# A change to a kernel

A Trainium2 kernel in raw Bass. Each change is traced through the code before it is run; then its result is given, and at the end why.

## The inputs

The reference program's inputs, by name, type and shape:

~~~text
x: float32 [8, 256, 512]
ctx_512: float32 [8, 256, 128]
L0_ffn_w_gate: float32 [2048, 512]
L0_ffn_w_up: float32 [2048, 512]
L0_ffn_w_down: float32 [512, 2048]
~~~

## The kernel

This version passes the check below. Parts that the changes do not touch are left out, as marked.

~~~python
from contextlib import ExitStack
import numpy as np
import concourse.bass as bass
from concourse import mybir
F32, BF16, F8, U32 = mybir.dt.float32, mybir.dt.bfloat16, mybir.dt.float8e4, mybir.dt.uint32
ALU, ACT, AX = mybir.AluOpType, mybir.ActivationFunctionType, mybir.AxisListType
P = 128
B, S, E = 8, 256, 512
NC = S // P
CTX = 128
D = 16
H, KV = E // D, CTX // D
G = H // KV
HH = H // 2
I = 2048
EC, IC = E // P, I // P
IB = 512
NB = I // IB
Q_TERMS, K_TERMS = (0, 0, 0, 1, 1, 2), (0, 1, 2, 0, 1, 0)
KROWS = D * len(Q_TERMS)
MROWS = KROWS + 3
QW = E + CTX
Q_GROUPS = ((0, 2), (2, 4), (4, 5))
BLK = 32
EPS = 1e-5
EXPONENT = 0x7F800000
MAG = 2.0 ** 22
LAG_STATS = -16
STATS_AHEAD, SOONER = 2, 4
LAG_LN = -15
LAG_QT = -14
LAG_LOW = -3
LAG_HIGH = 2
LAG_NEG = 4
LAG_M = 4
LAG_EXP = 6
LAG_PV = LAG_EXP + 1
LAG_OT = (LAG_EXP + 5, LAG_EXP + 9)
LAG_LN2 = LAG_EXP + 10
LAG_HT = LAG_LN2 + 2
LAG_FFN = LAG_LN2 + 3
LAG_DOWN = LAG_FFN + 2
STEPS = B * KV
DELAYS = (6, 5)
FIRST = LAG_STATS + DELAYS[0]
LAST = STEPS + LAG_DOWN + 2
LONE = STEPS + LAG_EXP
NORM = {"y": 0, "max": 0, "y8": 1, "yq": 1, "h": 2}
LATE_NORM = ({"y": LONE + 2, "max": LONE + 2, "y8": LONE + 2, "yq": LONE + 3, "h": LONE + 4},
             {"y": LONE + 4, "max": LONE + 5, "y8": LONE + 5, "yq": LONE + 6, "h": LONE + 7})
W_STEPS = range(FIRST, FIRST + 24)
LATE = 2
DOWN_SCALE = -32.0
def build(nc, x, ctx, w_gate, w_up, w_down, out):
    stack = ExitStack()
    with stack:
        def sb(name, shape, dt):
            return stack.enter_context(nc.sbuf_tensor(name, shape, dt))
        def ps(name, shape, dt=F32):
            return stack.enter_context(nc.psum_tensor(name, shape, dt))
        def sem(name):
            return stack.enter_context(nc.semaphore(name))
        wT = sb("wT", [P, 3, EC * I], BF16)
        xr = sb("xr", [P, B, NC, E], F32)
        qT = [sb(f"qT{i}", [MROWS, H, S], BF16) for i in range(2)]
        kT = [sb(f"kT{i}", [MROWS, KV, S], BF16) for i in range(3)]
        pt = [sb(f"pt{i}", [P, NC, G * S], F32) for i in range(2)]
        oT = sb("oT", [P, KV, S], F32)
        va = sb("va", [P, 4, NC, KV, 32], F32)
        qc = sb("qc", [P, NC, QW], F32)
        qTs = sb("qTs", [P, 3, QW // P, S], BF16)
        ident = sb("ident", [P, P], BF16)
        identf = sb("identf", [P, P], F32)
        minus = sb("minus", [P, P], BF16)
        neghalf = sb("neghalf", [P, NC], F32)
        stats = sb("stats", [P, NC, 6], F32)
        meanvar = sb("meanvar", [P, NC, 2], F32)
        veps = sb("veps", [P, NC], F32)
        rstd = sb("rstd", [P, NC], F32)
        shift = sb("shift", [P, NC], F32)
        nm = sb("nm", [P, 2, NC, H], F32)
        nres = sb("nres", [P, NC, HH], F32)
        ns = sb("ns", [P, NC, 3, HH], BF16)
        mT = sb("mT", [3 * HH, S], BF16)
        rden = sb("rden", [P, 16], F32)
        att = sb("att", [P, 2, 16, D], F32)
        res = sb("res", [P, E], F32)
        stats2 = sb("stats2", [P, NC, 6], F32)
        meanvar2 = sb("meanvar2", [P, NC, 2], F32)
        veps2 = sb("veps2", [P, NC], F32)
        rstd2 = sb("rstd2", [P, NC], F32)
        shift2 = sb("shift2", [P, NC], F32)
        ffn = sb("ffn", [P, 6144], F32)
        NBK = E // BLK
        y_max, y_exp, y_inv = (sb(n, [P, NBK], F32) for n in ("y_max", "y_exp", "y_inv"))
        u_max, u_inv = (sb(n, [P, IB // BLK], F32) for n in ("u_max", "u_inv"))
        u_exp = [sb(f"u_exp{i}", [P, IB // BLK], F32) for i in range(2)]
        def part(first, words, dt):
            v = ffn[:, first:first + words]
            return v if dt == F32 else v.bitcast(dt)
        y = part(4608, E, F32)
        th = part(512, IB, F32)
        gth = part(1536, IB, F32)
        u = [part(first, IB, F32) for first in (2048, 0)]
        u8, u8c, y8, y8c = (part(first, 128, F8) for first in (2816, 2944, 5120, 5248))
        uq, yq = (part(first, 256, BF16) for first in (3328, 5376))
        hT = part(5632, 512, BF16).rearrange("p (t c i) -> p t c i", t=2, c=EC)
        uT = part(4096, 512, BF16).rearrange("p (t c i) -> p t c i", t=2, c=IB // P)
        CH = 1024
        NCHUNK = 3 * I * E // (P * CH)
        WPER = NCHUNK // 3
        WB = CH // BLK
        wy = [part(CH * i, CH, F32) for i in range(2)]
        wsum = part(2 * CH, CH, F32)
        wq = [part(3 * CH + CH // 2 * i, CH // 2, BF16) for i in range(3)]
        late_x = xr[:, B - LATE:B].rearrange("p b c e -> p (b c e)")
        wnat = [late_x[:, CH * i:CH * i + CH] for i in range(2)] + [sb("wspare", [P, CH], F32)[:, :]]
        winv = [sb(f"winv{i}", [P, WB], F32) for i in range(2)]
        wexp = [sb(f"wexp{i}", [P, WB], F32) for i in range(3)]
        wmax = sb("wmax", [P, WB], F32)
        scores_ps = [ps(f"scores{i}", [P, 2 * S]) for i in range(3)]
        gate_ps = ps("gate_ps", [P, IB])
        up_ps = ps("up_ps", [P, IB])
        abank = ps("abank", [P, 512])
        wabs = ps("wabs", [P, CH])
        down_ps, obank = wabs[:, 0:E], wabs[:, 512:768]
        abank_bf = abank[:, :].bitcast(BF16)
        fbank_bf, hbank_bf = wabs[:, 768:1024].bitcast(BF16), obank.bitcast(BF16)
        wbank = [gate_ps[:, :].bitcast(BF16), up_ps[:, :].bitcast(BF16)]
        q_scratch = nc.dram_tensor("q_scratch", [B, 3, QW, S], BF16).ap()
        x_loaded = [sem(f"x_loaded{b}") for b in range(B)]
        ctx_loaded = sem("ctx_loaded")
        id_zero = sem("id_zero")
        id_one = sem("id_one")
        idf_one = sem("idf_one")
        va_zero = sem("va_zero")
        va_one = sem("va_one")
        k_ones = sem("k_ones")
        half_set = sem("half_set")
        w_max = sem("w_max")
        w_exp = sem("w_exp")
        w_inv = sem("w_inv")
        w_norm = sem("w_norm")
        w_abs = sem("w_abs")
        w_sum = sem("w_sum")
        w_rounded = sem("w_rounded")
        w_clipped = sem("w_clipped")
        w_scaledback = sem("w_scaledback")
        w_transposed = sem("w_transposed")
        w_placed = sem("w_placed")
        ln_stats = sem("ln_stats")
        ln_aggr = sem("ln_aggr")
        ln_veps = sem("ln_veps")
        ln_rstd = sem("ln_rstd")
        ln_shift = sem("ln_shift")
        ln_done = sem("ln_done")
        q_one = sem("q_one")
        q_less_one = sem("q_less_one")
        q_two = sem("q_two")
        q_less_two = sem("q_less_two")
        minus_one = sem("minus_one")
        va_set = sem("va_set")
        q_transposed = sem("q_transposed")
        q_stored = sem("q_stored")
        qT_low = sem("qT_low")
        qT_high = sem("qT_high")
        smax_ready = sem("smax_ready")
        max_done = sem("max_done")
        n_one = sem("n_one")
        n_res = sem("n_res")
        n_two = sem("n_two")
        n_three = sem("n_three")
        m_transposed = sem("m_transposed")
        m_loaded = sem("m_loaded")
        sexp_ready = sem("sexp_ready")
        exp_done = sem("exp_done")
        pv_done = sem("pv_done")
        o_transposed = sem("o_transposed")
        den_done = sem("den_done")
        x1_done = sem("x1_done")
        l2_stats = sem("l2_stats")
        l2_aggr = sem("l2_aggr")
        l2_veps = sem("l2_veps")
        l2_rstd = sem("l2_rstd")
# ... lines 185 to 215 left out
        def chunk_source(n):
            w, k = weights[n // WPER], n % WPER
            if n < 2 * WPER:
                return w[k * 256:(k + 1) * 256, :].rearrange("(r p) h -> p r h", p=P)
            return w[k // 2 * P:k // 2 * P + P, k % 2 * CH:k % 2 * CH + CH].rearrange("p (r h) -> p r h", r=2)
        def stage(s, lag):
            k = s - lag
            return k if 0 <= k < STEPS else None
        def batch(s, lag):
            k = s - lag
            return k // KV if 0 <= k < STEPS and k % KV == 0 else None
        def early(s, lag):
            for b, delay in enumerate(DELAYS):
                if s == lag + KV * b + delay:
                    return b
            b = batch(s, lag)
            return None if b is None or b < len(DELAYS) else b
        def first_stats(s):
            b = early(s + STATS_AHEAD, LAG_STATS)
            if b is not None and b >= SOONER:
                return b
            b = early(s, LAG_STATS)
            return b if b is not None and b < SOONER else None
        def half_batch(s, lag):
            k = s - lag
            return k // 4 if 0 <= k < STEPS and k % 4 == 0 else None
        def q_group(s):
            for b in range(B):
                for group in range(3):
                    if b < len(DELAYS) and s == LAG_QT + KV * b + DELAYS[b] + group:
                        return 3 * b + group
                    if b >= len(DELAYS) and s == LAG_QT + KV * b + (0, 3, 4)[group]:
                        return 3 * b + group
            return None
        def tile(s, lag):
            k = s - lag
            return k // NB if 0 <= k < STEPS and k % NB == 0 else None
        def norm(s, phase):
            for c in range(NC):
                if s == LATE_NORM[c][phase]:
                    return NC * (B - 1) + c
            t = tile(s, LAG_LN2 + NORM[phase])
            return None if t is None or t >= NC * (B - 1) else t
        def second_stats(s):
            if s == LONE + 1:
                return B - 1
            b = batch(s, LAG_LN2)
            return None if b == B - 1 else b
        def chunk(s, lag):
            return W_STEPS.index(s - lag) if s - lag in W_STEPS else None
        def extra_uses(s):
# ... lines 267 to 282 left out
            return [None, None]
        def in_q(s):
            uses, g = extra_uses(s), stage(s, LAG_PV)
            return g is not None and uses[0] is not None and uses[0][0] == "q" and pv_early(g)
        def values_last(s):
            return in_q(s) or stage(s, 0) is None
        def pv_early(g):
            return g + LAG_PV <= W_STEPS[-1] + 2
# ... lines 291 to 307 left out
        EARLY = sum(use[0] == "pv" for use in a_order)
# ... lines 309 to 312 left out
        def _(sp):
            sp.dma_start(xr[:, 0], x[0].rearrange("(c p) e -> p c e", p=P)).then_inc(x_loaded[0], 16)
            sp.dma_start(qc[:, :, E:QW], ctx[0].rearrange("(c p) e -> p c e", p=P)).then_inc(ctx_loaded, 16)
            for s in range(FIRST, LAST):
                b = early(s, LAG_STATS + 1)
                if b is not None and b + 1 < B:
                    if b + 1 == B - LATE:
                        sp.wait_ge(w_norm, NCHUNK)
                        sp.wait_ge(w_max, NCHUNK)
                    sp.dma_start(xr[:, b + 1], x[b + 1].rearrange("(c p) e -> p c e", p=P)).then_inc(x_loaded[b + 1], 16)
                i = q_group(s - 1)
# ... lines 324 to 380 left out
            def blocks(t):
                return t.rearrange("p (n o) -> p n o", o=BLK)
            def spread(t):
                n = t.shape[-1]
                return t.rearrange("p (n o) -> p n o", o=1).broadcast_to([P, n, BLK])
            def scale_u(s):
                v = stage(s, LAG_FFN + 1)
                if v is not None:
                    pool.wait_ge(u_inved, v + 1)
                    pool.wait_ge(u8c_done, v)
                    gp.tensor_tensor(blocks(u8), blocks(u[v % 2]), spread(u_inv[:, :]), ALU.mult, saturate=False).then_inc(u8_done, 1)
            def scale_y(s):
                t = norm(s, "y8")
                if t is not None:
                    pool.wait_ge(y_inved, t + 1)
                    pool.wait_ge(y8c_done, t)
                    gp.tensor_tensor(blocks(y8), blocks(y), spread(y_inv[:, :]), ALU.mult, saturate=False).then_inc(y8_done, 1)
            def second_scale(s):
                b = second_stats(s)
                if b is not None:
                    pool.wait_ge(l2_aggr, NC * (b + 1))
                    gp.tensor_scalar(veps2[:, :], meanvar2[:, :, 1], EPS, None, ALU.add).then_inc(l2_veps, 1)
                    pool.wait_ge(l2_veps, b + 1)
                    pool.wait_ge(l2_done, NC * b)
                    gp.tensor_tensor(rstd2[:, :], veps2[:, :], neghalf[:, :], ALU.pow).then_inc(l2_rstd, 1)
                    pool.wait_ge(l2_rstd, b + 1)
                    for c in range(NC):
                        gp.tensor_scalar(shift2[:, c:c + 1], meanvar2[:, c, 0:1], -1.0, rstd2[:, c:c + 1], ALU.mult, ALU.mult).then_inc(l2_shift, 1)
            def restore_u(s):
                v = stage(s, LAG_FFN + 1)
                if v is not None:
                    pool.wait_ge(u8c_done, v + 1)
                    pool.wait_ge(u_transposed, v)
                    gp.tensor_tensor(blocks(uq), blocks(u8c), spread(u_exp[v % 2][:, :]), ALU.mult).then_inc(uq_done, 1)
            def restore_y(s):
                t = norm(s, "yq")
                if t is not None:
                    pool.wait_ge(y8c_done, t + 1)
                    pool.wait_ge(h_transposed, t)
                    gp.tensor_tensor(blocks(yq), blocks(y8c), spread(y_exp[:, :]), ALU.mult).then_inc(yq_done, 1)
            def add_down(v):
                if v is not None and v % NB == NB - 1 and v < STEPS - 1:
                    pool.wait_ge(down_copied, v // NB + 1)
                    xt = xr[:, v // NB // NC, v // NB % NC]
                    gp.tensor_tensor(xt, xt, res[:, :], ALU.add).then_inc(out_done, 1)
            def add_heads(use):
                if use and use[0] == "o":
                    i = use[1]
                    b, half, c = i // 4, i // 2 % 2, i % 2
                    pool.wait_ge(abank_read, a_read["o", i])
                    xh = xr[:, b, c, half * 256:half * 256 + 256]
                    gp.tensor_tensor(xh, xh, att[:, c].rearrange("p h d -> p (h d)"), ALU.add).then_inc(x1_done, 1)
# ... lines 433 to 459 left out
                restore_u(s)
                restore_y(s)
                add_down(stage(s, LAG_DOWN + 1))
                b = first_stats(s)
                if b is not None:
                    pool.wait_ge(ln_aggr, 2 * (b + 1))
                    gp.tensor_scalar(veps[:, :], meanvar[:, :, 1], EPS, None, ALU.add).then_inc(ln_veps, 1)
                    pool.wait_ge(ln_veps, b + 1)
                    pool.wait_ge(ln_done, 2 * b)
                    gp.tensor_tensor(rstd[:, :], veps[:, :], neghalf[:, :], ALU.pow).then_inc(ln_rstd, 1)
                    pool.wait_ge(ln_rstd, b + 1)
                    for c in range(NC):
                        gp.tensor_scalar(shift[:, c:c + 1], meanvar[:, c, 0:1], -1.0, rstd[:, c:c + 1], ALU.mult, ALU.mult).then_inc(ln_shift, 1)
                for use in extra_uses(s):
                    add_heads(use)
            for s in range(LONE, LAST):
                uses = extra_uses(s)
                scale_u(s)
                add_heads(uses[0])
                restore_u(s)
                add_heads(uses[1])
                restore_y(s)
                scale_y(s)
                second_scale(s)
                if s > LONE:
                    add_down(stage(s, LAG_DOWN + 2))
        @block.scalar
        def _(act):
            sc = nc.scalar
            wg = wT[:, :, :].rearrange("p w (c i) -> p w c i", c=EC)
            wd = wT[:, 2, :].rearrange("p (c o) -> p c o", c=IC)
            def load_weights(n):
                act.dma_start(wnat[n % 3].rearrange("p (r h) -> p r h", r=2), chunk_source(n)).then_inc(w_loaded[n % 3], 16)
            def exps(s, n):
                g = stage(s, LAG_EXP)
                if g is None:
                    return
                if n == 0 and g >= 2:
                    act.wait_ge(pv_done, g - 1)
                tc, hp = n // 2, n % 2
                act.wait_ge(sexp_ready, 4 * g + n + 1)
                sc.activation(pt[g % 2][:, tc, hp * 512:hp * 512 + 512], s_bank["exp", 4 * g + n][:, :], ACT.Exp,
                              scale=float(D) ** -0.5).then_inc(exp_done, 1)
            def q_term(use, term):
                if not use or use[0] != "q":
                    return
                b, (first, last) = use[1] // 3, Q_GROUPS[use[1] % 3]
                if term == 0 and first == 0:
                    act.wait_ge(q_stored, 16 * b)
                act.wait_ge((q_transposed, q_less_one, q_less_two)[term], use[1] + 1)
                sc.activation(qTs[:, term, first:last, :].rearrange("p q s -> p (q s)"), abank[:, 0:(last - first) * S],
                              ACT.Copy).then_inc((q_one, q_two, abank_read)[term], 1)
                if term == 2 and last == QW // P and b + 1 < B:
                    act.wait_ge(q_transposed, 3 * (b + 1))
                    act.wait_ge(va_set, NC * (b + 1))
                    act.dma_start(qc[:, :, E:QW], ctx[b + 1].rearrange("(c p) e -> p c e", p=P)).then_inc(ctx_loaded, 16)
            def attended(s):
                g = stage(s, LAG_PV)
                if g is not None:
                    act.wait_ge(pv_done, g + 1)
                    if g >= KV:
                        act.wait_ge(o_transposed, 4 * (g // KV - 1) + 2 * (g % KV // 4) + 2)
                    if pv_early(g):
                        sc.activation(oT[:, g % KV, :], abank[:, 0:S], ACT.Copy).then_inc(abank_read, 1)
                    else:
                        sc.activation(oT[:, g % KV, :], obank, ACT.Copy).then_inc(o_copied, 1)
            def extra(use):
                if use and use[0] == "m":
                    act.wait_ge(m_transposed, use[1] + 1)
                    act.wait_ge(m_loaded, 48 * use[1])
                    sc.activation(mT[:, :], abank_bf[0:3 * HH, 0:S], ACT.Copy).then_inc(abank_read, 1)
            def copy_down(s):
                v = stage(s, LAG_DOWN + 1)
                if v is not None and v % NB == NB - 1 and v < STEPS - 1:
                    act.wait_ge(down_done, v + 1)
                    act.wait_ge(out_done, v // NB)
                    sc.activation(res[:, :], down_ps, ACT.Copy, scale=DOWN_SCALE).then_inc(down_copied, 1)
            def tanh_gate(s):
                v = stage(s, LAG_FFN)
                if v is not None:
                    act.wait_ge(gate_ready, v + 1)
                    act.wait_ge(gth_done, v)
                    sc.activation(th, gate_ps[:, :], ACT.Tanh, scale=-2.0).then_inc(th_done, 1)
            def silu_gate(s):
                v = stage(s, LAG_FFN)
                if v is not None:
                    act.wait_ge(gate_ready, v + 1)
                    act.wait_ge(gth_done, v)
                    act.wait_ge(u_done, v - 1)
                    sc.activation((gth, th)[v % 2], gate_ps[:, :], ACT.Silu, scale=-4.0).then_inc(gth_done, 1)
            def copy_u(s):
                v = stage(s, LAG_DOWN)
                if v is not None:
                    act.wait_ge(u_transposed, v + 1)
                    if norm(s, "h") is not None:
                        act.wait_ge(h_transposed, norm(s, "h") + 1)
                    if v >= 2:
                        act.wait_ge(down_done, v - 1)
                    sc.activation(uT[:, v % 2].rearrange("p c i -> p (c i)"), fbank_bf[:, 0:IB], ACT.Copy).then_inc(fbank_read, 1)
            def copy_h(s):
                t = norm(s, "h")
                if t is not None:
                    act.wait_ge(h_transposed, t + 1)
                    if t >= 2:
                        act.wait_ge(up_ready, NB * (t - 1))
                    sc.activation(hT[:, t % 2].rearrange("p c i -> p (c i)"), hbank_bf[:, 0:E], ACT.Copy).then_inc(fbank_read, 1)
            def normalise(s):
                t = norm(s, "y")
                if t is not None:
                    act.wait_ge(l2_shift, t + 1)
                    act.wait_ge(y8_done, t)
                    sc.activation(y, xr[:, t // NC, t % NC], ACT.Identity, bias=shift2[:, t % NC:t % NC + 1],
                                  scale=rstd2[:, t % NC:t % NC + 1]).then_inc(l2_done, 1)
            for n in range(3):
                load_weights(n)
            act.wait_ge(id_one, 1)
            for i in range(3):
                sc.activation(kT[i][KROWS:MROWS, :, :].rearrange("p h s -> p (h s)"),
                              ident[KROWS:MROWS, 0:1].broadcast_to([MROWS - KROWS, KV * S]),
                              ACT.Copy, scale=0.0, bias=1.0).then_inc(k_ones, 1)
            for s in range(FIRST, LONE):
                uses = extra_uses(s)
                n = chunk(s, 1)
                if n is not None:
                    act.wait_ge(w_norm, n + 1)
                    if n >= 1:
                        act.wait_ge(w_rounded, n)
                    sc.activation(wabs[:, :], wy[n % 2], ACT.Abs, scale=MAG).then_inc(w_abs, 1)
                    if n + 3 < NCHUNK:
                        act.wait_ge(w_max, n + 1)
                        load_weights(n + 3)
                exps(s, 0)
                copy_down(s)
                tanh_gate(s)
                extra(uses[0])
                q_term(uses[0], 0)
                exps(s, 1)
                copy_u(s)
                copy_h(s)
                q_term(uses[0], 1)
                exps(s, 2)
                if in_q(s):
                    q_term(uses[0], 2)
                if not values_last(s):
                    attended(s)
                n = chunk(s, 4)
                if n is not None:
                    w, k = n // WPER, n % WPER
                    act.wait_ge(w_transposed, n + 1)
                    if w < 2:
                        sc.activation(wg[:, w, :, k * 256:k * 256 + 256].rearrange("p c (r i) -> p r c i", r=2),
                                      wbank[n % 2].rearrange("p (r c i) -> p r c i", r=2, c=EC), ACT.Copy).then_inc(w_placed, 1)
                    else:
                        sc.activation(wd[:, k % 2 * 8:k % 2 * 8 + 8, k // 2 * P:k // 2 * P + P],
                                      wbank[n % 2].rearrange("p (c i) -> p c i", c=8), ACT.Copy).then_inc(w_placed, 1)
                exps(s, 3)
                m_copy = half_batch(s, LAG_M) is not None and uses[0] is None
                if m_copy:
                    extra(uses[1])
                if values_last(s) and not in_q(s):
                    attended(s)
                normalise(s)
                if in_q(s):
                    attended(s)
                else:
                    q_term(uses[0], 2)
                if not m_copy:
                    extra(uses[1])
                b = early(s, LAG_LN)
                if b is not None:
                    act.wait_ge(ln_shift, 2 * (b + 1))
                    act.wait_ge(q_transposed, 3 * b)
                    for c in range(NC):
                        sc.activation(qc[:, c, 0:E], xr[:, b, c], ACT.Identity, bias=shift[:, c:c + 1],
                                      scale=rstd[:, c:c + 1]).then_inc(ln_done, 1)
                    act.wait_ge(ctx_loaded, 16 * (b + 1))
                    act.wait_ge(va_one, 1)
                    if b >= 4:
                        act.wait_ge(pv_done, KV * (b - 3))
                    for c in range(NC):
                        sc.activation(va[:, b % 4, c, :, 0:D], qc[:, c, E:QW].rearrange("p (h d) -> p h d", d=D),
                                      ACT.Copy).then_inc(va_set, 1)
            for s in range(LONE, LAST):
                attended(s)
                silu_gate(s)
                copy_h(s)
                copy_u(s)
                copy_down(s)
                normalise(s)
        @block.vector
        def _(dve):
            ve = nc.vector
            def block_max(out_, in_):
                return ve.tensor_reduce(out_, in_.rearrange("p (n o) -> p n o", o=BLK), AX.X, ALU.max,
                                        apply_absolute_value=True)
            def exponent(out_, in_):
                return ve.tensor_scalar(out_.bitcast(U32), in_.bitcast(U32), EXPONENT, None, ALU.bitwise_and)
            def inverse(out_, in_, power):
                return ve.tensor_scalar(out_.bitcast(U32), in_.bitcast(U32), -1.0, float((254 - power) << 23),
                                        ALU.mult, ALU.add)
            def row_max(s, n):
                g = stage(s, 0)
                if g is None:
                    return
                b, hp, c = g // KV, n // 2, n % 2
                if n == 0 and g % 4 == 0 and b >= 2:
                    dve.wait_ge(n_res, 2 * (b - 2) + g % KV // 4 + 1)
                dve.wait_ge(smax_ready, 4 * g + n + 1)
                h = G * (g % KV) + 2 * hp
                scores = s_bank["max", 4 * g + n][:, :].rearrange("p (h s) -> p h s", h=2)
                ve.tensor_reduce(nm[:, b % 2, c, h:h + 2], scores, AX.X, ALU.max, negate=True).then_inc(max_done, 1)
            def normalise_heads(use):
                if not use or use[0] != "o":
                    return
                i = use[1]
                ot = abank[:, :].rearrange("p (h d) -> p h d", d=32)
                dve.wait_ge(o_transposed, i + 1)
                ve.reciprocal(rden[:, :], ot[:, :, D]).then_inc(den_done, 1)
                dve.wait_ge(den_done, i + 1)
                if i >= 2:
                    dve.wait_ge(x1_done, i - 1)
                ve.tensor_tensor(att[:, i % 2], ot[:, :, 0:D],
                                 rden[:, :].rearrange("p (h o) -> p h o", o=1).broadcast_to([P, 16, D]),
                                 ALU.mult).then_inc(abank_read, 1)
            def weights_max(s):
                n = chunk(s, 0)
                if n is not None:
                    dve.wait_ge(w_loaded[n % 3], 16 * (n // 3 + 1))
                    block_max(wmax[:, :], wnat[n % 3]).then_inc(w_max, 1)
            def weights_exponent(s):
                n = chunk(s, 0)
                if n is not None:
                    dve.wait_ge(w_max, n + 1)
                    if n >= 3:
                        dve.wait_ge(w_scaledback, n - 2)
                    exponent(wexp[n % 3][:, :], wmax[:, :]).then_inc(w_exp, 1)
            def weights_inverse(s):
                n = chunk(s, 0)
                if n is not None:
                    dve.wait_ge(w_exp, n + 1)
                    if n >= 2:
                        dve.wait_ge(w_norm, n - 1)
                    inverse(winv[n % 2][:, :], wexp[n % 3][:, :], -2).then_inc(w_inv, 1)
            def weights_add(s):
                n = chunk(s, 1)
                if n is not None:
                    dve.wait_ge(w_abs, n + 1)
                    if n >= 1:
                        dve.wait_ge(w_rounded, n)
                    ve.scalar_tensor_tensor(wsum, wabs[:, :], 1.5 * MAG, wy[n % 2], ALU.max, ALU.add).then_inc(w_sum, 1)
            def weights_round(s):
                n = chunk(s, 1)
                if n is not None:
                    dve.wait_ge(w_sum, n + 1)
                    if n >= 3:
                        dve.wait_ge(w_transposed, n - 2)
                    ve.scalar_tensor_tensor(wq[n % 3], wabs[:, :], 1.5 * MAG, wsum, ALU.max, ALU.subtract).then_inc(w_rounded, 1)
            def weights_clip(s):
                n = chunk(s, 2)
                if n is not None:
                    dve.wait_ge(w_rounded, n + 1)
                    ve.tensor_scalar(wq[n % 3], wq[n % 3], 6.0, -6.0, ALU.min, ALU.max).then_inc(w_clipped, 1)
            def clip_u(s):
                v = stage(s, LAG_FFN + 1)
                if v is not None:
                    dve.wait_ge(u8_done, v + 1)
                    dve.wait_ge(uq_done, v)
                    ve.tensor_scalar(u8c, u8, 7.5 / 64, -7.5 / 64, ALU.min, ALU.max, saturate=False).then_inc(u8c_done, 1)
            late_max, late_exp = scores_ps[0][:, 0:IB // BLK], scores_ps[0][:, IB // BLK:2 * IB // BLK]
            def max_u(s):
                vb = stage(s, LAG_FFN + 1)
                if vb is not None:
                    dve.wait_ge(u_done, vb + 1)
                    block_max(late_max if s >= LONE else u_max[:, :], u[vb % 2]).then_inc(u_maxed, 1)
            def exponent_u(s):
                vb = stage(s, LAG_FFN + 1)
                if vb is not None:
                    dve.wait_ge(u_maxed, vb + 1)
                    if vb >= 2:
                        dve.wait_ge(uq_done, vb - 1)
                    exponent(u_exp[vb % 2][:, :], u_max[:, :]).then_inc(u_exped, 1)
            def scales_u(s):
                vb = stage(s, LAG_FFN + 1)
                if vb is not None:
                    dve.wait_ge(u_maxed, vb + 1)
                    exponent(late_exp, late_max).then_inc(u_exped, 1)
                    dve.wait_ge(u_exped, vb + 1)
                    dve.wait_ge(u8_done, vb)
                    inverse(u_inv[:, :], late_exp, 4).then_inc(u_inved, 1)
                    dve.wait_ge(uq_done, vb - 1)
                    exponent(u_exp[vb % 2][:, :], late_max).then_inc(u_kept, 1)
            def inverse_u(s):
                vb = stage(s, LAG_FFN + 1)
                if vb is not None:
                    dve.wait_ge(u_exped, vb + 1)
                    dve.wait_ge(u8_done, vb)
                    inverse(u_inv[:, :], u_exp[vb % 2][:, :], 4).then_inc(u_inved, 1)
            def second_stats_rows(s):
                bs = second_stats(s)
                if bs is not None:
                    dve.wait_ge(x1_done, 4 * bs + 4)
                    dve.wait_ge(l2_aggr, NC * bs)
                    for c in range(NC):
                        ve.bn_stats(stats2[:, c], xr[:, bs, c]).then_inc(l2_stats, 1)
            def second_aggregate(s):
                bs = second_stats(s)
                if bs is not None:
                    dve.wait_ge(l2_veps, bs)
                    dve.wait_ge(l2_shift, NC * bs)
                    for c in range(NC):
                        dve.wait_ge(l2_stats, NC * bs + c + 1)
                        ve.bn_aggr(meanvar2[:, c], stats2[:, c]).then_inc(l2_aggr, 1)
            def multiply_gate(s):
                vg = stage(s, LAG_FFN)
                if vg is not None:
                    dve.wait_ge(th_done, vg + 1)
                    dve.wait_ge(u_done, vg)
                    ve.scalar_tensor_tensor(gth, th, 1.0, gate_ps[:, :], ALU.add, ALU.mult).then_inc(gth_done, 1)
            def multiply_up(s):
                vg = stage(s, LAG_FFN)
                if vg is not None:
                    dve.wait_ge(up_ready, vg + 1)
                    dve.wait_ge(gth_done, vg + 1)
                    if vg >= 2:
                        dve.wait_ge(u8_done, vg - 1)
                        dve.wait_ge(u_maxed, vg - 1)
                    ve.tensor_tensor(u[vg % 2], gth, up_ps[:, :], ALU.mult).then_inc(u_done, 1)
            def multiply_silu(s):
                vg = stage(s, LAG_FFN)
                if vg is not None:
                    dve.wait_ge(up_ready, vg + 1)
                    dve.wait_ge(gth_done, vg + 1)
                    dve.wait_ge(u8_done, vg - 1)
                    dve.wait_ge(u_maxed, vg - 1)
                    ve.scalar_tensor_tensor(u[vg % 2], (gth, th)[vg % 2], -0.5, up_ps[:, :], ALU.mult, ALU.mult).then_inc(u_done, 1)
            def clip_y(s):
                t1 = norm(s, "yq")
                if t1 is not None:
                    dve.wait_ge(y8_done, t1 + 1)
                    dve.wait_ge(yq_done, t1)
                    ve.tensor_scalar(y8c, y8, 7.5 / 64, -7.5 / 64, ALU.min, ALU.max, saturate=False).then_inc(y8c_done, 1)
# ... lines 801 to 845 left out
                    for c in range(NC):
                        dve.wait_ge(ln_stats, 2 * b + c + 1)
                        dve.wait_ge(ln_veps, b)
                        dve.wait_ge(ln_done, 2 * b)
                        ve.bn_aggr(meanvar[:, c], stats[:, c]).then_inc(ln_aggr, 1)
                if t is not None:
                    dve.wait_ge(y_exped, t + 1)
                    inverse(y_inv[:, :], y_exp[:, :], 4).then_inc(y_inved, 1)
            dve.wait_ge(exp_done, 4 * STEPS)
            for s in range(LONE, LAST):
                uses = extra_uses(s)
                v = stage(s, LAG_DOWN + 1)
                if v == STEPS - 1:
                    dve.wait_ge(down_done, v + 1)
                    ve.scalar_tensor_tensor(xr[:, v // NB // NC, v // NB % NC], down_ps, DOWN_SCALE,
                                            xr[:, v // NB // NC, v // NB % NC], ALU.mult, ALU.add).then_inc(out_done, 1)
                max_u(s)
                normalise_heads(uses[0])
                scales_u(s)
                clip_y(s)
                multiply_silu(s)
                normalise_heads(uses[1])
                clip_u(s)
                second_stats_rows(s)
                second_aggregate(s)
                t = norm(s, "max")
                if t is not None:
                    dve.wait_ge(l2_done, t + 1)
                    block_max(y_max[:, :], y).then_inc(y_maxed, 1)
                    dve.wait_ge(y_maxed, t + 1)
                    dve.wait_ge(yq_done, t)
                    exponent(y_exp[:, :], y_max[:, :]).then_inc(y_exped, 1)
                    dve.wait_ge(y_exped, t + 1)
                    inverse(y_inv[:, :], y_exp[:, :], 4).then_inc(y_inved, 1)
        @block.tensor
        def _(pe):
            te = nc.tensor
            pe.wait_ge(id_one, 1)
            pe.wait_ge(idf_one, 1)
            def max_scores(s, n):
                g = stage(s, 0)
                if g is None:
                    return
                b, kv, hp, c = g // KV, g % KV, n // 2, n % 2
                if n == 0 and kv == 0:
                    pe.wait_ge(qT_low, 192 * (b + 1))
                if n == 0 and kv == 4:
                    pe.wait_ge(qT_high, 96 * (b + 1))
                kind, before = s_before["max", 4 * g + n] or (None, 0)
                if kind == "max":
                    pe.wait_ge(max_done, before + 1)
                if kind == "exp":
                    pe.wait_ge(exp_done, before + 1)
                for j in range(2):
                    last = te.matmul(s_bank["max", 4 * g + n][:, j * S:j * S + S], qT[b % 2][0:KROWS, G * kv + 2 * hp + j, c * P:c * P + P],
                                     kT[b % 3][0:KROWS, kv, :], start=True, stop=True)
                last.then_inc(smax_ready, 1)
            def exp_scores(s, n):
                g = stage(s, LAG_EXP)
                if g is None:
                    return
                b, kv, tc, hp = g // KV, g % KV, n // 2, n % 2
                if n == 0 and g == 0:
                    pe.wait_ge(k_ones, 3)
                if n == 0 and kv % 4 == 0:
                    pe.wait_ge(m_loaded, 48 * (g // 4 + 1))
                kind, before = s_before["exp", 4 * g + n] or (None, 0)
                if kind == "max":
                    pe.wait_ge(max_done, before + 1)
                if kind == "exp":
                    pe.wait_ge(exp_done, before + 1)
                h = G * kv + 2 * hp
                te.matmul(s_bank["exp", 4 * g + n][:, :], kT[b % 3][0:MROWS, kv, tc * P:tc * P + P],
                          qT[b % 2][0:MROWS, h:h + 2, :].rearrange("p h s -> p (h s)"), start=True, stop=True).then_inc(sexp_ready, 1)
            def extra(use):
                if not use:
                    return
                kind, i = use
                if kind == "q":
                    b, (first, end) = i // 3, Q_GROUPS[i % 3]
                    pe.wait_ge(ln_done, 2 * (b + 1))
                    pe.wait_ge(ctx_loaded, 16 * (b + 1))
                    pe.wait_ge(abank_read, a_read[use] - 1)
                    for q in range(first, end):
                        for c in range(NC):
                            at = (q - first) * S + c * P
                            last = te.matmul(abank[:, at:at + P], qc[:, c, q * P:q * P + P], identf[:, :], is_transpose=True,
                                             start=(at == 0), stop=(q == end - 1 and c == NC - 1))
                    last.then_inc(q_transposed, 1)
                if kind == "m":
                    pe.wait_ge(n_three, i + 1)
                    pe.wait_ge(abank_read, a_read[use] - 1)
                    for c in range(NC):
                        last = te.transpose(abank_bf[0:3 * HH, c * P:c * P + P], ns[:, c].rearrange("p t h -> p (t h)"), ident[:, :])
                    last.then_inc(m_transposed, 1)
                if kind == "o":
                    b, half, c = i // 4, i // 2 % 2, i % 2
                    pe.wait_ge(abank_read, a_read[use] - 1)
                    g = KV * b + 4 * half + 3
                    if not pv_early(g):
                        pe.wait_ge(o_copied, g + 1 - EARLY)
                    for j in range(4):
                        last = te.transpose(abank[:, j * P:j * P + P], oT[:, 4 * half + j, c * P:c * P + P], identf[:, :])
                    last.then_inc(o_transposed, 1)
            def q_less(use, term):
                if not use or use[0] != "q":
                    return
                first, end = Q_GROUPS[use[1] % 3]
                pe.wait_ge(minus_one, 1)
                pe.wait_ge((q_one, q_two)[term], use[1] + 1)
                te.matmul(abank[:, 0:(end - first) * S], minus[:, :], qTs[:, term, first:end, :].rearrange("p q s -> p (q s)"),
                          start=False, stop=True, skip_group_check=True).then_inc((q_less_one, q_less_two)[term], 1)
            def values(s):
                g = stage(s, LAG_PV)
                if g is not None:
                    pe.wait_ge(exp_done, 4 * g + 4)
                    pe.wait_ge(va_set, NC * (g // KV + 1))
                    if pv_early(g):
                        pe.wait_ge(abank_read, a_read["pv", g] - 1)
                    else:
                        pe.wait_ge(fbank_read, f_before(s + 1 if s < LONE else s))
                    if g == EARLY:
                        pe.wait_ge(w_rounded, NCHUNK)
                    if g > EARLY:
                        pe.wait_ge(o_copied, g - EARLY)
                    home = abank[:, 0:S] if pv_early(g) else obank
                    for tc in range(NC):
                        for j in range(G):
                            last = te.matmul(home[32 * j:32 * j + 32, :], va[:, g // KV % 4, tc, g % KV, :],
                                             pt[g % 2][:, tc, j * S:j * S + S], start=(tc == 0), stop=(tc == NC - 1))
                    last.then_inc(pv_done, 1)
            def f_before(s):
                return sum(stage(r, LAG_DOWN) is not None for r in range(FIRST, s)) + sum(norm(r, "h") is not None for r in range(FIRST, s))
            def late_values(s):
                return max(0, (STEPS if s >= LONE else s - LAG_PV) - EARLY)
            def gate(s):
                vf = stage(s, LAG_FFN)
                if vf is not None:
                    t, col = vf // NB, vf % NB * IB
                    if vf == 0:
                        pe.wait_ge(w_placed, NCHUNK)
                    pe.wait_ge(fbank_read, f_read["h", t])
                    pe.wait_ge(gth_done, vf)
                    for c in range(EC):
                        last = te.matmul(gate_ps[:, :], hT[:, t % 2, c, :], wT[:, 0, c * I + col:c * I + col + IB],
                                         start=(c == 0), stop=(c == EC - 1))
                    last.then_inc(gate_ready, 1)
            def u_transposes(s):
                vd = stage(s, LAG_DOWN)
                if vd is not None:
                    pe.wait_ge(uq_done, vd + 1)
                    pe.wait_ge(fbank_read, f_before(s))
                    pe.wait_ge(o_copied, late_values(s))
                    for j in range(IB // P):
                        last = te.transpose(fbank_bf[:, j * P:(j + 1) * P], uq[:, j * P:(j + 1) * P], ident[:, :])
                    last.then_inc(u_transposed, 1)
            def h_transposes(s):
                tn = norm(s, "h")
                if tn is not None:
                    pe.wait_ge(yq_done, tn + 1)
                    pe.wait_ge(fbank_read, f_before(s))
                    pe.wait_ge(o_copied, late_values(s))
                    if tn == 0:
                        pe.wait_ge(w_rounded, NCHUNK)
                    for j in range(EC):
                        last = te.transpose(hbank_bf[:, j * P:j * P + P], yq[:, j * P:j * P + P], ident[:, :])
                    last.then_inc(h_transposed, 1)
            def up(s):
                vf = stage(s, LAG_FFN)
                if vf is not None:
                    pe.wait_ge(u_done, vf)
                    t, col = vf // NB, vf % NB * IB
                    for c in range(EC):
                        last = te.matmul(up_ps[:, :], hT[:, t % 2, c, :], wT[:, 1, c * I + col:c * I + col + IB],
                                         start=(c == 0), stop=(c == EC - 1))
                    last.then_inc(up_ready, 1)
            def down(s):
                v = stage(s, LAG_DOWN)
                if v is not None:
                    blk = v % NB
                    pe.wait_ge(fbank_read, f_read["u", v])
                    if blk == 0:
                        pe.wait_ge(down_copied, v // NB)
                    for j in range(IB // P):
                        c = blk * (IB // P) + j
                        last = te.matmul(down_ps, uT[:, v % 2, j, :], wT[:, 2, c * E:c * E + E],
                                         start=(c == 0), stop=(c == IC - 1))
                    last.then_inc(down_done, 1)
            for s in range(FIRST, LONE):
                uses = extra_uses(s)
                exp_scores(s, 0)
                max_scores(s, 0)
                gate(s)
                extra(uses[0])
                exp_scores(s, 1)
                max_scores(s, 1)
                u_transposes(s)
                if stage(s, 0) is not None:
                    h_transposes(s)
                up(s)
                if stage(s, 0) is None:
                    h_transposes(s)
                q_less(uses[0], 0)
                exp_scores(s, 2)
                max_scores(s, 2)
                if in_q(s):
                    q_less(uses[0], 1)
                if not values_last(s):
                    values(s)
                exp_scores(s, 3)
                max_scores(s, 3)
                if not in_q(s):
                    q_less(uses[0], 1)
                m_first = half_batch(s, LAG_M) is not None and uses[0] is None
                if m_first:
                    extra(uses[1])
                if values_last(s) and not in_q(s):
                    values(s)
                down(s)
                if in_q(s):
                    values(s)
                if not m_first:
                    extra(uses[1])
                n = chunk(s, 3)
                if n is not None:
                    pe.wait_ge(w_scaledback, n + 1)
                    if n >= 2:
                        pe.wait_ge(w_placed, n - 1)
                    for j in range(CH // P):
                        last = te.transpose(wbank[n % 2][:, j * P:(j + 1) * P], wq[n % 3][:, j * P:j * P + P], ident[:, :])
                    last.then_inc(w_transposed, 1)
            for s in range(LONE, LAST):
                uses = extra_uses(s)
                values(s)
                gate(s)
                extra(uses[0])
                if s == LONE:
                    u_transposes(s)
                    h_transposes(s)
                up(s)
                extra(uses[1])
                if s > LONE:
                    if stage(s, LAG_DOWN) is not None:
                        down(s - 1)
                    u_transposes(s)
                    h_transposes(s)
                if stage(s, LAG_DOWN) == STEPS - 1:
                    down(s)
_INS = ["x", "ctx_512", "L0_ffn_w_gate", "L0_ffn_w_up", "L0_ffn_w_down"]
def kernel(**inputs):
    import concourse.bacc as bacc
    from concourse.bass_utils import run_bass_kernel_spmd
    nc = bacc.Bacc("TRN2", target_bir_lowering=False, num_devices=1)
    arrays, args = {}, []
    for name in _INS:
        a = np.ascontiguousarray(inputs[name])
        arrays[f"in_{name}"] = a
        args.append(nc.dram_tensor(f"in_{name}", a.shape, mybir.dt.from_np(a.dtype), kind="ExternalInput").ap())
    args.append(nc.dram_tensor("out_0", (B, S, E), F32, kind="ExternalOutput").ap())
    build(nc, *args)
    r = run_bass_kernel_spmd(nc, [arrays], core_ids=[0])
    return r.results[0]["out_0"]
~~~

## The check

Each version is built for the chip and then run in the instruction-level simulator with its race detector on. The run must end, and the outputs must be finite and agree with the reference within bounds. A version can fail by a data race, a semaphore race, a deadlock, NaN or inf, wrong values, a read of memory that it has not written, or a refusal by the build. The simulator fills memory that was never written with NaN and refuses most reads of bytes that still belong to an earlier tile.

## Change 1, to the kernel above

~~~diff
--- before.py
+++ after.py
@@ -41,7 +41,7 @@
 LAG_FFN = LAG_LN2 + 3
 LAG_DOWN = LAG_FFN + 2
 STEPS = B * KV
-DELAYS = (6, 5)
+DELAYS = (8, 5)
 FIRST = LAG_STATS + DELAYS[0]
 LAST = STEPS + LAG_DOWN + 2
 LONE = STEPS + LAG_EXP
@@ -597,11 +597,6 @@
                 copy_u(s)
                 copy_h(s)
                 q_term(uses[0], 1)
-                exps(s, 2)
-                if in_q(s):
-                    q_term(uses[0], 2)
-                if not values_last(s):
-                    attended(s)
                 n = chunk(s, 4)
                 if n is not None:
                     w, k = n // WPER, n % WPER
@@ -612,6 +607,11 @@
                     else:
                         sc.activation(wd[:, k % 2 * 8:k % 2 * 8 + 8, k // 2 * P:k // 2 * P + P],
                                       wbank[n % 2].rearrange("p (c i) -> p c i", c=8), ACT.Copy).then_inc(w_placed, 1)
+                exps(s, 2)
+                if in_q(s):
+                    q_term(uses[0], 2)
+                if not values_last(s):
+                    attended(s)
                 exps(s, 3)
                 m_copy = half_batch(s, LAG_M) is not None and uses[0] is None
                 if m_copy:
@@ -983,7 +983,7 @@
                 if vf is not None:
                     t, col = vf // NB, vf % NB * IB
                     if vf == 0:
-                        pe.wait_ge(w_placed, NCHUNK)
+                        pe.wait_ge(w_placed, NCHUNK - 1)
                     pe.wait_ge(fbank_read, f_read["h", t])
                     pe.wait_ge(gth_done, vf)
                     for c in range(EC):
@@ -1014,6 +1014,8 @@
                 vf = stage(s, LAG_FFN)
                 if vf is not None:
                     pe.wait_ge(u_done, vf)
+                    if vf == 0:
+                        pe.wait_ge(w_placed, NCHUNK)
                     t, col = vf // NB, vf % NB * IB
                     for c in range(EC):
                         last = te.matmul(up_ps[:, :], hT[:, t % 2, c, :], wT[:, 1, c * I + col:c * I + col + IB],
~~~

### Trace

1. Hunks, in order.
   - `DELAYS` goes from (6, 5) to (8, 5). `FIRST` moves from -10 to -8 and `W_STEPS` from -10..13 to -8..15. `early`, `q_group` and `pv_early` move with them.
   - The scalar engine's weight placement, `chunk(s, 4)` (reads `wbank`, writes `wT`, increments `w_placed`), moves ahead of `exps(s, 2)`, `q_term(.., 2)` and `attended`.
   - `gate` at vf 0 waits `w_placed` for 23 instead of 24.
   - `up` at vf 0 gains a wait on `w_placed` for 24.

2. Start-up of batch 0. Stats run at -16+8 = -8, which is the first loop step. LN runs at -7 and the q groups at -6, -5, -4. Batch 1 has LN at -2 and groups at -1, 0, 1; batch 2 has groups at 2, 5, 6. Do they collide? No two share a step. In `early`, the default `batch` branch returns only b >= 2, so step -8 yields only b=0. x[1] is issued at -7, before stats of batch 1 at -3. The next ctx is issued after the last q term at -4, and LN at -2 waits `ctx_loaded` 32.

3. Stores and loads of q. `i = q_group(s - 1)` puts the last batch 0 store at s=-3, the same step as `LAG_LOW`. A low load placed ahead of that store on the same queue could block itself. The printed line computes the store index first; the load lines are left out. The tensor engine needs `qT_low` only at s=0. The printed lines show no fault.

4. Weight timeline. NCHUNK is 24. Chunk 23 has maximum at s=15, absolute value and rounding at 16, clipping at 17, transposes at 18, placement at 19. Chunk 22 is placed at 18. The first `gate` and `tanh_gate` fall at s = LAG_FFN = 19.

5. Would `gate` deadlock? At 19 the scalar engine runs `tanh_gate` (waits `gate_ready`) before placing chunk 23. A wait for 24 would close a cycle. The new wait is 23, met by the placement at step 18.

6. Can `gate` overwrite unread PSUM? Chunk 22 is in `wbank[0]` = `gate_ps`, chunk 23 in `wbank[1]` = `up_ps`. Count 23 covers chunk 22's read, so `gate_ps` is free. The scalar read of chunk 23 is in another bank; the Trainium skill makes a collision a matter of bank and quadrant, so these do not collide. `up` writes `up_ps` only after 24.

7. Does the new wait in `up` make a cycle at 19? Ahead of the placement the scalar engine has exps 0, `tanh_gate`, `extra(uses[0])`, q term 0, exps 1, copies, q term 1. The tensor engine issues exp scores 0 and 1, gate and `extra(uses[0])` ahead of `up`. Q term 1 is the danger: it needs `q_less(uses[0], 0)`, issued after `up`. Batch 4 has q groups at 18, 21, 22 and batch 3 at 10, 13, 14, so `q_group(19)` is None (`extra_uses` is partly left out). `copy_h` needs k=19-18=1 divisible by 4, so it is None, and `copy_u` starts at 21. No cycle shows.

8. Weight contents. Chunks 0-7 are gate, 8-15 up, 16-23 down. Count 23 covers everything `gate` reads. `down` starts at 21, after the tensor engine has met 24.

9. Shared `ffn` words. `th` is 512..1023, inside `wy[0]`, last used by chunk 22, whose placement precedes `gate_ready`. `gth` is 1536..2047, inside `wy[1]`, which chunk 23 used. Its writer is the vector engine, which has already waited `w_abs` 24, and in `weights_clip` `w_rounded` 24. `u[0]` overlaps `wsum` and is written after `up`. `uT` is 4096..4607, in `wq[2]`, written at 21 after chunk 23's placement. `y`, `y8`, `yq` and `hT` begin at 4608, past `wq`.

10. `wabs` against attention. `pv_early` now holds for g+7 <= 17, so g <= 10, and EARLY should be 11 (the construction of `a_order` is left out). Value product g=11 at 18 is the first in `obank` and waits `w_rounded` 24, reached at 16. `h_transposes` at 18 waits the same count, with `late_values(18)` = 11-11 = 0. `values` then waits `f_before(19)` = 1, and `copy_h(18)` comes ahead of `attended`. No cycle.

11. `abank` at the newly early steps 16 and 17. No q group falls there, so no transposed q sum can lose its written bits to a `start=True` product. Step 18 has a q group, but g=11 is already late. Step 16 has an m use, like steps 8 and 12, which were early before; `a_read` counts the order. `attended` at 15..17 waits `o_transposed` 2.

12. Moved placement. It waits `w_transposed`, incremented at the end of tensor step s-1. That step needs only `w_placed` n-1, placed one scalar step earlier, and nothing later. The exps behind it are only delayed.

13. Semaphores: `w_placed` still has one incrementing engine, and both new waits name one prefix of its in-order increments. No new operand appears.

14. No fault was found. The riskiest access is the first `up` matmul into `up_ps` against the read of chunk 23, closed by `pe.wait_ge(w_placed, NCHUNK)`. The remaining risk lies in the hidden load order at s=-3 and in the hidden use placement. The forecast is a pass.

Verdict before the run: it passes the check (chance of passing: 85 in 100).

### Result

The version passed the check. It also gave the right result on a Trainium2 chip.

## Why change 1 passed

A near version deadlocked:

~~~text
DeadlockException: Deadlock detected!
simulate(): machine quiescent with 18 timeline(s) still parked — deadlock:
  Core 0: PE waits for ACT, ACT waits for PE.
  Core 0: PE is stuck at I-5876 (Matmult, kernel.py:956): q_one (Sem133) is 4 and must be >= 5. ACT I-1493 (Activation, kernel.py:510) would add 1, but comes 8 instructions after I-1481, where ACT is stuck; 18 more instructions would add to it.
  Core 0: ACT is stuck at I-1481 (Activation, kernel.py:633): q_transposed (Sem139) is 5 and must be >= 6. PE I-5903 (Matmult, kernel.py:932) would add 1, but comes 20 instr
~~~

From that version to this one:

~~~diff
--- before.py
+++ after.py
@@ -42,5 +42,5 @@
 LAG_DOWN = LAG_FFN + 2
 STEPS = B * KV
-DELAYS = (8, 7)
+DELAYS = (8, 5)
 FIRST = LAG_STATS + DELAYS[0]
 LAST = STEPS + LAG_DOWN + 2
@@ -598,9 +598,4 @@
                 copy_h(s)
                 q_term(uses[0], 1)
-                exps(s, 2)
-                if in_q(s):
-                    q_term(uses[0], 2)
-                if not values_last(s):
-                    attended(s)
                 n = chunk(s, 4)
                 if n is not None:
@@ -613,4 +608,9 @@
                         sc.activation(wd[:, k % 2 * 8:k % 2 * 8 + 8, k // 2 * P:k // 2 * P + P],
                                       wbank[n % 2].rearrange("p (c i) -> p c i", c=8), ACT.Copy).then_inc(w_placed, 1)
+                exps(s, 2)
+                if in_q(s):
+                    q_term(uses[0], 2)
+                if not values_last(s):
+                    attended(s)
                 exps(s, 3)
                 m_copy = half_batch(s, LAG_M) is not None and uses[0] is None
~~~

The tightest place is step 1. There the scalar engine normalises batch 2 (-15 + 16 = 1) behind `act.wait_ge(q_transposed, 3 * b)`, which is 6, and then copies its values into `va` behind `act.wait_ge(ctx_loaded, 16 * (b + 1))`, which is 48.

With `DELAYS = (8, 5)` batch 1's q groups run at -1, 0 and 1. Group 5 is transposed in step 1, and its `q_term(uses[0], 2)`, which issues batch 2's context load, precedes the normalisation in that step. The margin is zero steps. The kept 5 protects it, as in the earlier passing kernel.

With 7 the groups fall at 1, 2 and 3. The message fits: ACT needs `q_transposed` 6 and has 5. PE has transposed group 4 in step 2, and its `q_less` waits for `q_one` 5, due from ACT's step 2, behind the stuck instruction. The rule comes from code and message: each engine meets its waits in program order. `q_group` would also return group 4 at step 2 and drop batch 2's first group.

The moved placement matters separately. At step 19 `up` waits for 24 placements, and PE issues `exp_scores(s, 2)` after `up`. The old scalar order, with `exps(s, 2)` before chunk 23's placement, would likely close a second cycle (not run; the near version stopped earlier). The new order breaks it.

The trace in hindsight. Steps 4 to 8 decided the handover correctly: chunk 22 is placed at 18, chunk 23 at 19, and `gate` needs 23.

The real near-miss was not closed. Step 2 lists groups -1, 0, 1 without testing them against batch 2's normalisation and value copies at 1 and their waits for 6 and 48. Step 7 calls q term 1 "the danger" but does not name the `exps(s, 2)` order.

Step 12 is false in "needs only `w_placed` n-1": that block also waits `pe.wait_ge(w_scaledback, n + 1)`.

Step 3 rested on left-out load lines, steps 7 and 11 on the partly hidden `extra_uses`, and step 10 on the left-out `a_order`. The pass settles these for the simulator, and the right chip result agrees.

To carry over. When a start-up delay in a step-scheduled kernel changes, recompute for each batch the step of its last q group against the next batch's normalisation, which waits for that group's transposes, and the value copies behind it, which wait for the context load. When a placement wait moves into `up`, check that the scalar engine reaches the placement before any wait on scores issued after `up`.
